# A change to a kernel

A Trainium2 kernel in Tile for eight cores. Each change is traced through the code before it is run; then its result is given, and at the end why.

## The inputs

From the reference program:

~~~python
kernel_name = 'mk_xattn_ffn_d1_seqx_r4_336b1c'
~~~

The reference program's inputs, by name, type and shape, before any split over the cores:

~~~text
x: bfloat16 [8, 256, 256]
ctx_1024: bfloat16 [8, 256, 256]
L0_xattn_W_q: bfloat16 [256, 256]
L0_xattn_W_k: bfloat16 [256, 256]
L0_xattn_W_v: bfloat16 [256, 256]
L0_xattn_b_v: bfloat16 [256]
L0_xattn_W_o: bfloat16 [256, 256]
L0_xattn_b_o: bfloat16 [256]
L0_ffn_wg: bfloat16 [256, 8]
L0_ffn_w1: bfloat16 [8, 256, 1024]
L0_ffn_b1: bfloat16 [8, 1024]
L0_ffn_w2: bfloat16 [8, 1024, 256]
L0_ffn_b2: bfloat16 [8, 256]
~~~

## The kernel

This version passes the check below.

~~~python
import contextlib
import numpy as np
import ml_dtypes
import concourse.bass as bass
from concourse import mybir
BF = mybir.dt.bfloat16
F32 = mybir.dt.float32
ALU = mybir.AluOpType
ACT = mybir.ActivationFunctionType
AX = mybir.AxisListType
R8 = ("core_a", "core_b", "hbm")
NEG = -1.0e30
C_ID, C_N0, C_N1, C_T0, C_T1, C_US, C_ON, C_IO, C_END = 0, 128, 256, 384, 512, 640, 768, 896, 1152
def input_shard_spec():
    return {"x": (R8, None, None), "ctx_1024": (R8, None, None)}
def _tables():
    p = np.arange(128)[:, None]
    f = np.arange(128)[None, :]
    c = np.zeros((128, C_END), np.float32)
    c[:, C_ID:C_ID + 128] = p == f
    strict = np.where(f < p, 0.0, NEG)
    first = strict.copy()
    first[0, 0] = 0.0
    c[:, C_N0:C_N0 + 128] = first
    c[:, C_N1:C_N1 + 128] = strict
    c[:, C_T0:C_T0 + 128] = first.T
    c[:, C_T1:C_T1 + 128] = strict.T
    c[:, C_US:C_US + 128] = p < f
    c[:, C_ON:C_ON + 128] = 1.0
    c[:, C_IO:C_IO + 256] = np.arange(256)[None, :] - 256.0
    rank = np.zeros((8, 128, 16), np.float32)
    for r in range(8):
        rank[r, :, :r] = 1.0
    rank[:, :, 8] = -(p[:, 0] % 32 == 16).astype(np.float32)
    rank[:, :, 9] = 1e-5
    return c.astype(ml_dtypes.bfloat16), rank
def kernel(tc, ins, outs):
    nc = tc.nc
    out = outs[0]
    V, S, G, T = nc.vector, nc.scalar, nc.gpsimd, nc.tensor
    ctab, rtab = _tables()
    ctab = nc.inline_tensor(ctab, "ctab")
    rtab = nc.inline_tensor(rtab, "rtab")
    with contextlib.ExitStack() as es:
        cp = es.enter_context(tc.tile_pool(name="consts", bufs=1))
        wp = es.enter_context(tc.tile_pool(name="weights", bufs=1))
        ap = es.enter_context(tc.tile_pool(name="acts", bufs=1))
        tp = es.enter_context(tc.tile_pool(name="tmp", bufs=2))
        ps = es.enter_context(tc.tile_pool(name="ps", bufs=1, space=bass.MemoryType.PSUM))
        def big(name, shape=(128, 1024), dt=F32):
            return ps.tile(list(shape), dt, tag="w", bufs=3, name=name)
        def one(name, shape=(128, 512), dt=F32):
            return ps.tile(list(shape), dt, tag="q", bufs=2, name=name)
        S.preload_act_table_set("natural_log_exp_and_others")
        zz = cp.tile([128, 512], BF, name="zz")
        wqp = wp.tile([128, 2, 16, 32], BF, name="wqp")
        wkp = wp.tile([128, 2, 16, 32], BF, name="wkp")
        V.memset(zz[:], 0.0)
        G.memset(wkp[:], 0.0)
        V.memset(wqp[:], 0.0)
        warm = big("warm")
        for i in range(8):
            T.matmul(warm[:, 0:512], lhsT=zz[:, 0:128], rhs=zz[:], start=True, stop=True)
        x_sb = ap.tile([128, 2, 256], BF, name="x_sb")
        c_sb = ap.tile([128, 2, 256], BF, name="c_sb")
        ct = cp.tile([128, C_END], BF, name="ct")
        wraw = {n: wp.tile([128, 2, 256], BF, name="w" + n) for n in "qkvo"}
        ld = lambda n: ins["L0_xattn_W_" + n][:, :].rearrange("(k p) f -> p k f", p=128)
        rt = cp.tile([128, 16], F32, name="rt")
        brow = cp.tile([1, 2, 256], BF, name="brow")
        nc.sync.dma_start(out=x_sb[:], in_=ins["x"][0].rearrange("(a p) d -> p a d", p=128))
        nc.scalar.dma_start(out=c_sb[:], in_=ins["ctx_1024"][0].rearrange("(a p) d -> p a d", p=128))
        nc.sync.dma_start(out=ct[:], in_=ctab[:, :])
        nc.scalar.dma_start(out=wraw["k"][:], in_=ld("k"))
        nc.sync.dma_start(out=wraw["q"][:], in_=ld("q"))
        pid = nc.sync.partition_id()
        nc.sync.dma_start(out=rt[:], in_=rtab[bass.ds(pid, 1), :, :].rearrange("o p r -> (o p) r"))
        nc.sync.dma_start(out=wraw["v"][:], in_=ld("v"))
        nc.sync.dma_start(out=brow[:, 0, :], in_=ins["L0_xattn_b_v"][:].unsqueeze(0))
        nc.sync.dma_start(out=brow[:, 1, :], in_=ins["L0_xattn_b_o"][:].unsqueeze(0))
        nc.sync.dma_start(out=wraw["o"][:], in_=ld("o"))
        wg = wp.tile([128, 2, 8], BF, name="wg")
        nc.sync.dma_start(out=wg[:], in_=ins["L0_ffn_wg"][:, :].rearrange("(k p) e -> p k e", p=128))
        b1raw = cp.tile([64, 128], BF, name="b1raw")
        nc.sync.dma_start(out=b1raw[:], in_=ins["L0_ffn_b1"][:, :].rearrange("e (t p) -> (e t) p", p=128))
        b2sb = cp.tile([8, 256], BF, name="b2sb")
        nc.sync.dma_start(out=b2sb[:], in_=ins["L0_ffn_b2"][:, :])
        w1, w2 = [], []
        for e in range(8):
            a = wp.tile([128, 2, 1024], BF, name=f"w1_{e}")
            b = wp.tile([128, 8, 256], BF, name=f"w2_{e}")
            nc.sync.dma_start(out=a[:], in_=ins["L0_ffn_w1"][e].rearrange("(k p) h -> p k h", p=128))
            nc.sync.dma_start(out=b[:], in_=ins["L0_ffn_w2"][e].rearrange("(k p) h -> p k h", p=128))
            w1.append(a)
            w2.append(b)
        ident = ct[:, C_ID:C_ID + 128]
        ones = ct[:, C_ON:C_ON + 128]
        ustrict = ct[:, C_US:C_US + 128]
        krow, eps = rt[:, 8:9], rt[:, 9:10]
        def mask4(c):
            return ct[:, c:c + 128].unsqueeze(1).to_broadcast([128, 4, 128])
        S.copy(out=wkp[:, :, :, 0:16], in_=wraw["k"][:].rearrange("p k (h c) -> p k h c", c=16))
        G.tensor_scalar(out=wqp[:, :, :, 0:16], in0=wraw["q"][:].rearrange("p k (h c) -> p k h c", c=16), scalar1=0.25, scalar2=None, op0=ALU.mult)
        mpad = ap.tile([128, 2, 16, 32], BF, name="mpad")
        G.memset(mpad[:], 0.0)
        va = ap.tile([128, 2, 16, 17], BF, name="va")
        G.memset(va[:, :, :, 16:17], 1.0)
        mskp = ap.tile([128, 2, 2, 8], BF, name="mskp")
        G.memset(mskp[:], 0.0)
        def ln_tile(src, dst, t, nm, eng):
            st = tp.tile([128, 6], F32, name=f"st{nm}{t}", tag="st")
            mv = tp.tile([128, 2], F32, name=f"mv{nm}{t}", tag="mv")
            rs = tp.tile([128, 1], F32, name=f"rs{nm}{t}", tag="rs")
            V.bn_stats(out=st[:], in_=src[:, t, :])
            V.bn_aggr(out=mv[:], in_=st[:])
            S.activation(out=rs[:], in_=mv[:, 1:2], func=ACT.Ln, bias=eps)
            S.activation(out=rs[:], in_=rs[:], func=ACT.Exp, scale=-0.5)
            eng.tensor_scalar(out=dst[:, t, :], in0=src[:, t, :], scalar1=mv[:, 0:1], scalar2=rs[:], op0=ALU.subtract, op1=ALU.mult)
        def transp_t(src, dst, t, eng, nm):
            w = big(f"tp{nm}{t}", (128, 2, 128), BF)
            for k in range(2):
                T.transpose(w[:, k, :], src[:, t, k * 128:(k + 1) * 128], ident)
            eng(dst[:, :, t * 128:(t + 1) * 128], w[:])
        vcopy = lambda o, i: V.tensor_copy(out=o, in_=i)
        scopy = lambda o, i: S.copy(out=o, in_=i)
        cT = ap.tile([128, 2, 256], BF, name="cT")
        xT = ap.tile([128, 2, 256], BF, name="xT")
        xn = ap.tile([128, 2, 256], BF, name="xn")
        for t in range(2):
            transp_t(c_sb, cT, t, scopy, "c")
        for t in range(2):
            ln_tile(x_sb, xn, t, "1", V)
        kps = big("kps")
        kb = ap.tile([128, 4, 256], BF, name="kb")
        for q in range(4):
            for k in range(2):
                T.matmul(kps[:, q * 256:(q + 1) * 256], lhsT=wkp[:, k, 4 * q:4 * q + 4, :].rearrange("p h c -> p (h c)"), rhs=cT[:, k, :], start=(k == 0), stop=(k == 1))
        for hf in range(2):
            S.activation(out=kb[:, 2 * hf:2 * hf + 2, :].rearrange("p q t -> p (q t)"), in_=kps[:, hf * 512:(hf + 1) * 512], func=ACT.Identity, bias=krow)
        for t in range(2):
            transp_t(xn, xT, t, vcopy, "x")
        qps = [one(f"qps{i}", (128, 2, 256)) for i in range(2)]
        qb = ap.tile([128, 4, 256], BF, name="qb")
        for q in range(4):
            for k in range(2):
                T.matmul(qps[q // 2][:, q % 2, :], lhsT=wqp[:, k, 4 * q:4 * q + 4, :].rearrange("p h c -> p (h c)"), rhs=xT[:, k, :], start=(k == 0 and q % 2 == 0), stop=(k == 1), skip_group_check=True)
        for i in range(2):
            V.tensor_copy(out=qb[:, 2 * i:2 * i + 2, :], in_=qps[i][:])
        vps = big("vps")
        for t in range(2):
            o = vps[:, t * 256:(t + 1) * 256]
            T.matmul(o, lhsT=ones[0:1, :], rhs=brow[:, 0, :], start=True, stop=False)
            for k in range(2):
                T.matmul(o, lhsT=cT[:, k, t * 128:(t + 1) * 128], rhs=wraw["v"][:, k, :], start=False, stop=(k == 1))
        S.copy(out=va[:, :, :, 0:16], in_=vps[:, 0:512].rearrange("p (t h c) -> p t h c", t=2, c=16))
        def scores(nm, lhs, rhs, lt, rt_, jp, mask):
            sp = big(nm)
            for q in range(4):
                for j2 in range(2):
                    j = 2 * jp + j2
                    o = j2 * 512 + q * 128
                    T.matmul(sp[:, o:o + 128], lhsT=lhs[32 * j:32 * j + 32, q, lt * 128:(lt + 1) * 128], rhs=rhs[32 * j:32 * j + 32, q, rt_ * 128:(rt_ + 1) * 128], start=(q == 0 or mask is None), stop=(mask is None), skip_group_check=True)
            if mask is not None:
                for j2 in range(2):
                    T.matmul(sp[:, j2 * 512:(j2 + 1) * 512], lhsT=ident, rhs=mask4(mask), start=False, stop=True, skip_group_check=True)
            return sp
        mx4 = mpad[:].rearrange("p t (q j) c -> p t j q c", j=4)
        mtmp = ap.tile([128, 2, 2, 2, 4], F32, name="mtmp")
        qb2 = ap.tile([128, 4, 256], BF, name="qb2")
        pT = ap.tile([128, 3, 16, 128], BF, name="pT")
        def rmax(dst, sp):
            V.tensor_reduce(out=dst, in_=sp[:].rearrange("p (j q i) -> p j q i", j=2, q=4), axis=AX.X, op=ALU.max)
        def addmax(t, jp, eng):
            P = slice(64 * jp, 64 * jp + 64)
            for q in range(4):
                T.matmul(qps[q // 2][P, q % 2, t * 128:(t + 1) * 128], lhsT=mpad[:, t, 4 * q + 2 * jp:4 * q + 2 * jp + 2, :].rearrange("p h c -> p (h c)"), rhs=ident, start=False, stop=True, skip_group_check=True)
            for i in range(2):
                eng(qb2[P, 2 * i:2 * i + 2, t * 128:(t + 1) * 128], qps[i][P, :, t * 128:(t + 1) * 128])
        def expo(sp, blk, jp):
            S.activation(out=pT[:, blk].rearrange("p (q j) i -> p j q i", j=4)[:, 2 * jp:2 * jp + 2], in_=sp[:].rearrange("p (j q i) -> p j q i", j=2, q=4), func=ACT.Exp)
        def smax1(jp):
            for jt in range(2):
                rmax(mtmp[:, jp, jt], scores(f"s1_{jp}{jt}", qb, kb, 1, jt, jp, C_N1 if jt else None))
            V.tensor_tensor(out=mx4[:, 1, 2 * jp:2 * jp + 2, :, 16], in0=mtmp[:, jp, 0], in1=mtmp[:, jp, 1], op=ALU.max)
        def smax0(jp):
            rmax(mx4[:, 0, 2 * jp:2 * jp + 2, :, 16], scores(f"s0_{jp}", qb, kb, 0, 0, jp, C_N0))
        def sexp1(jp):
            expo(scores(f"t1_{jp}", kb, qb2, 0, 1, jp, None), 1, jp)
            expo(scores(f"t2_{jp}", kb, qb2, 1, 1, jp, C_T1), 2, jp)
        def sexp0(jp):
            expo(scores(f"t0_{jp}", kb, qb2, 0, 0, jp, C_T0), 0, jp)
        smax1(0)
        addmax(1, 0, scopy)
        smax1(1)
        sexp1(0)
        addmax(1, 1, scopy)
        smax0(0)
        sexp1(1)
        addmax(0, 0, scopy)
        smax0(1)
        sexp0(0)
        addmax(0, 1, vcopy)
        sexp0(1)
        b1T = cp.tile([128, 64], F32, name="b1T")
        acc = ap.tile([128, 2, 256], F32, name="acc")
        x2 = ap.tile([128, 2, 256], BF, name="x2")
        x2T = ap.tile([128, 2, 256], BF, name="x2T")
        at = ap.tile([128, 2, 256], BF, name="at")
        aT = ap.tile([128, 2, 256], BF, name="aT")
        rden = ap.tile([128, 2, 16], F32, name="rden")
        lg = ap.tile([128, 2, 8], F32, name="lg")
        mx = ap.tile([128, 2, 8], F32, name="mx")
        for t in (1, 0):
            avp = one(f"avp{t}")
            for j in range(4):
                for q in range(4):
                    h = 4 * q + j
                    o = avp[:, h * 17:h * 17 + 17]
                    if t == 0:
                        T.matmul(o, lhsT=pT[:, 0, h, :], rhs=va[:, 0, h, :], start=True, stop=True)
                    else:
                        T.matmul(o, lhsT=pT[:, 1, h, :], rhs=va[:, 0, h, :], start=True, stop=False)
                        T.matmul(o, lhsT=pT[:, 2, h, :], rhs=va[:, 1, h, :], start=False, stop=True)
            av4 = avp[:, 0:272].rearrange("p (h c) -> p h c", c=17)
            V.reciprocal(out=rden[:, t, :], in_=av4[:, :, 16])
            V.tensor_tensor(out=at[:, t].rearrange("p (h c) -> p h c", c=16), in0=av4[:, :, 0:16], in1=rden[:, t, :].unsqueeze(2).to_broadcast([128, 16, 16]), op=ALU.mult)
            transp_t(at, aT, t, scopy, "a")
            op_ = one(f"op{t}", (128, 256))
            T.matmul(op_[:], lhsT=ones[0:1, :], rhs=brow[:, 1, :], start=True, stop=False)
            for k in range(2):
                T.matmul(op_[:], lhsT=aT[:, k, t * 128:(t + 1) * 128], rhs=wraw["o"][:, k, :], start=False, stop=(k == 1))
            V.tensor_tensor(out=acc[:, t], in0=op_[:], in1=x_sb[:, t], op=ALU.add)
            ln_tile(acc, x2, t, "2", V)
            transp_t(x2, x2T, t, vcopy, "y")
            lps = one(f"lps{t}", (128, 8))
            for k in range(2):
                T.matmul(lps[:], lhsT=x2T[:, k, t * 128:(t + 1) * 128], rhs=wg[:, k, :], start=(k == 0), stop=(k == 1))
            V.tensor_copy(out=lg[:, t], in_=lps[:])
            V.max(out=mx[:, t, :], in_=lg[:, t, :])
        bp = big("bp", (128, 64), BF)
        T.transpose(bp[:], b1raw[:], ident[0:64, 0:64])
        S.copy(out=b1T[:], in_=bp[:])
        m12 = ap.tile([128, 2, 8], BF, name="m12")
        msk = ap.tile([128, 2, 2, 8], BF, name="msk")
        V.tensor_tensor(out=m12[:], in0=lg[:], in1=mx[:, :, 1:2].to_broadcast([128, 2, 8]), op=ALU.is_ge)
        cps = big("cps")
        T.matmul(cps[:, 0:16], lhsT=ustrict, rhs=m12[:].rearrange("p t e -> p (t e)"), start=True, stop=False)
        G.tensor_copy(out=mskp[:, 0, 1, :], in_=m12[:, 0, :])
        T.matmul(cps[:, 0:16], lhsT=ones, rhs=mskp[:, 0].rearrange("p t e -> p (t e)"), start=False, stop=True)
        lsel = ap.tile([128, 2, 8], F32, name="lsel")
        V.scalar_tensor_tensor(out=lsel[:], in0=m12[:], scalar=-256.0, in1=cps[:, 0:16].rearrange("p (t e) -> p t e", t=2), op0=ALU.mult, op1=ALU.add)
        pe_ = ap.tile([128, 2, 8, 128], BF, name="pe_")
        for e in range(8):
            for t in range(2):
                V.tensor_scalar(out=pe_[:, t, e, :], in0=ct[:, C_IO:C_IO + 128], scalar1=lsel[:, t, e:e + 1], scalar2=None, op0=ALU.is_equal)
        xd = ap.tile([128, 8, 2, 128], BF, name="xd")
        for eg in range(2):
            dps = big(f"dps{eg}")
            for m in range(2):
                for t in range(2):
                    T.matmul(dps[:, m * 512:(m + 1) * 512], lhsT=x2[:, t, m * 128:(m + 1) * 128], rhs=pe_[:, t, 4 * eg:4 * eg + 4, :].rearrange("p e s -> p (e s)"), start=(t == 0), stop=(t == 1))
            (scopy if eg else vcopy)(xd[:, 4 * eg:4 * eg + 4].rearrange("p e m s -> p m e s"), dps[:].rearrange("p (m e s) -> p m e s", m=2, e=4))
        V.tensor_tensor(out=msk[:, 0], in0=lg[:], in1=mx[:, :, 0:1].to_broadcast([128, 2, 8]), op=ALU.is_ge)
        V.tensor_tensor(out=msk[:, 1], in0=m12[:], in1=msk[:, 0], op=ALU.subtract)
        G.tensor_copy(out=mskp[:, :, 1, :], in_=msk[:, :, 0, :])
        df = ap.tile([128, 2], F32, name="df")
        V.tensor_tensor(out=df[:], in0=mx[:, :, 1], in1=mx[:, :, 0], op=ALU.subtract)
        rr = ap.tile([128, 2, 2], F32, name="rr")
        S.activation(out=rr[:, 1, :], in_=df[:], func=ACT.Exp)
        g1 = ap.tile([128, 2, 2], F32, name="g1")
        V.tensor_scalar(out=rr[:, 0, :], in0=rr[:, 1, :], scalar1=1.0, scalar2=None, op0=ALU.add)
        V.reciprocal(out=g1[:, 0, :], in_=rr[:, 0, :])
        V.tensor_tensor(out=g1[:, 1, :], in0=g1[:, 0, :], in1=rr[:, 1, :], op=ALU.mult)
        cps2 = one("cps2")
        for t in range(2):
            T.matmul(cps2[:, 0:16], lhsT=ones, rhs=msk[:, :, t, :], start=(t == 0), stop=(t == 1))
        cnt = ap.tile([128, 16], F32, name="cnt")
        V.tensor_copy(out=cnt[:], in_=cps2[:, 0:16])
        call = ap.tile([128, 8, 16], F32, name="call")
        with tc.collective(replica_groups=[list(range(8))], shared_outs=[call[:]], sems=1) as cc:
            (recv,) = cc.sems
            inc = cc.remote_dma_broadcast_einops(call[:], cnt[:], remote_sem=recv, repeat="R p f -> S p R f")
            cc.wait_inc(recv, inc, acquire=[call[:]])
        cps3 = one("cps3")
        T.matmul(cps3[:, 0:32], lhsT=ustrict, rhs=msk[:].rearrange("p k t e -> p (k t e)"), start=True, stop=False)
        T.matmul(cps3[:, 0:32], lhsT=ones, rhs=mskp[:].rearrange("p k t e -> p (k t e)"), start=False, stop=True)
        lp = ap.tile([128, 2, 2, 8], F32, name="lp")
        V.tensor_copy(out=lp[:], in_=cps3[:, 0:32].rearrange("p (k t e) -> p k t e", k=2, t=2))
        cw = ap.tile([128, 8, 16], F32, name="cw")
        G.tensor_tensor(out=cw[:], in0=call[:], in1=rt[:, 0:8].unsqueeze(2).to_broadcast([128, 8, 16]), op=ALU.mult)
        base = ap.tile([128, 16], F32, name="base")
        V.tensor_reduce(out=base[:], in_=cw[:].rearrange("p r c -> p c r"), axis=AX.X, op=ALU.add)
        tot = ap.tile([128, 8], F32, name="tot")
        V.tensor_reduce(out=tot[:], in_=call[:, :, 0:8].rearrange("p r c -> p c r"), axis=AX.X, op=ALU.add)
        G.tensor_tensor(out=base[:, 8:16], in0=base[:, 8:16], in1=tot[:], op=ALU.add)
        vld = ap.tile([128, 2, 2, 8], F32, name="vld")
        G.tensor_tensor(out=vld[:], in0=lp[:], in1=base[:].rearrange("p (k e) -> p k e", k=2).unsqueeze(2).to_broadcast([128, 2, 2, 8]), op=ALU.add)
        V.scalar_tensor_tensor(out=vld[:], in0=vld[:], scalar=512.0, in1=msk[:], op0=ALU.is_lt, op1=ALU.mult)
        G.tensor_tensor(out=vld[:], in0=vld[:], in1=g1[:].unsqueeze(3).to_broadcast([128, 2, 2, 8]), op=ALU.mult)
        gate = ap.tile([128, 2, 8], BF, name="gate")
        G.tensor_tensor(out=gate[:], in0=vld[:, 0], in1=vld[:, 1], op=ALU.add)
        ptb = ap.tile([128, 2, 8, 128], BF, name="ptb")
        for t in range(2):
            pps = big(f"pps{t}", (128, 8, 128), BF)
            for e in range(8):
                T.transpose(pps[:, e, :], pe_[:, t, e, :], ident)
            vcopy(ptb[:, t], pps[:])
        gps = big("gps", (128, 512))
        for e in range(8):
            for t in range(2):
                T.matmul(gps[:, e:e + 1], lhsT=pe_[:, t, e, :], rhs=gate[:, t, e:e + 1], start=(t == 0), stop=(t == 1))
        gs = ap.tile([128, 8], F32, name="gs")
        V.tensor_copy(out=gs[:], in_=gps[:, 0:8])
        gtp = big("gtp", (8, 2, 128), BF)
        for t in range(2):
            T.transpose(gtp[:, t, :], gate[:, t, :], ident)
        gT = ap.tile([8, 2, 128], BF, name="gT")
        V.tensor_copy(out=gT[:], in_=gtp[:])
        comb = one("comb", (128, 2, 256))
        for t in range(2):
            T.matmul(comb[:, t, :], lhsT=gT[:, t, :], rhs=b2sb[:], start=(t == 0), stop=False, skip_group_check=True)
        for e in range(8):
            hps = big(f"h{e}")
            hT = tp.tile([128, 8, 128], BF, name=f"hT{e}", tag="hT")
            for ht in range(8):
                for k in range(2):
                    T.matmul(hps[:, ht * 128:(ht + 1) * 128], lhsT=w1[e][:, k, ht * 128:(ht + 1) * 128], rhs=xd[:, e, k, :], start=(k == 0), stop=(k == 1))
            for ht in range(8):
                bias = b1T[:, e * 8 + ht:e * 8 + ht + 1]
                o, i = hT[:, ht, :], hps[:, ht * 128:(ht + 1) * 128]
                if ht < 4:
                    S.activation(out=o, in_=i, func=ACT.Relu, bias=bias)
                else:
                    V.tensor_scalar(out=o, in0=i, scalar1=bias, scalar2=0.0, op0=ALU.add, op1=ALU.max)
            yps = one(f"y{e}", (128, 256))
            for ht in range(8):
                T.matmul(yps[:], lhsT=hT[:, ht, :], rhs=w2[e][:, ht, :], start=(ht == 0), stop=(ht == 7))
            ysb = tp.tile([128, 256], BF, name=f"ysb{e}", tag="ysb")
            S.activation(out=ysb[:], in_=yps[:], func=ACT.Copy, scale=gs[:, e:e + 1])
            for t in range(2):
                T.matmul(comb[:, t, :], lhsT=ptb[:, t, e, :], rhs=ysb[:], start=False, stop=(e == 7), skip_group_check=True)
        fin = ap.tile([128, 2, 256], BF, name="fin")
        every = ap.tile([128, 8, 512], BF, name="every")
        V.tensor_tensor(out=fin[:], in0=comb[:], in1=acc[:], op=ALU.add)
        with tc.collective(replica_groups=[list(range(8))], shared_outs=[every[:]], sems=1) as cc:
            (recv,) = cc.sems
            inc = cc.remote_dma_broadcast_einops(every[:], fin[:].rearrange("p t d -> p (t d)"), remote_sem=recv, repeat="R p f -> S p R f")
            cc.wait_inc(recv, inc, acquire=[every[:]])
        for r in range(8):
            (nc.sync if r % 2 else nc.scalar).dma_start(out=out[r].rearrange("(a p) d -> p a d", p=128), in_=every[:, r].rearrange("p (a d) -> p a d", a=2))
~~~

## The check

Each version is built for the chip and then run in the instruction-level simulator with its race detector on. The run must end, and the outputs must be finite and agree with the reference within bounds. A version can fail by a data race, a semaphore race, a deadlock, NaN or inf, wrong values, a read of memory that it has not written, or a refusal by the build. The simulator fills memory that was never written with NaN and refuses most reads of bytes that still belong to an earlier tile. Tile gives a tile its slot at its first write; tiles of one tag take their slots in the order in which the code first writes them, while other ready work may be reordered; a deadlock over slots is found when the kernel is built. The race detector takes semaphore waits and drains, with what follows from them, as order. Queue order serves between TensorE's matmuls and transposes, except in the row-tile case below; on another engine it does not order a compute instruction's write after an earlier compute instruction's read, whatever the distance. It also counts as data races, when nothing orders them, two engines on one PSUM bank and 32-partition quadrant, reads included; two matmuls from different row tiles of one tiling mode into one bank and quadrant; and two Pool instructions in which different Q7 cores both read or both write the same 16 partitions, the cores being counted from each operand's start partition. A wait on an engine's compute instruction covers its earlier compute instructions. Most reads of SBUF or PSUM bytes last written under another tensor's name are refused, padding included.

## Change 1, to the kernel above

~~~diff
--- before.py
+++ after.py
@@ -5,12 +5,15 @@
 from concourse import mybir
 BF = mybir.dt.bfloat16
 F32 = mybir.dt.float32
+I32 = mybir.dt.int32
+U32 = mybir.dt.uint32
+ET = mybir.EngineType
 ALU = mybir.AluOpType
 ACT = mybir.ActivationFunctionType
 AX = mybir.AxisListType
 R8 = ("core_a", "core_b", "hbm")
 NEG = -1.0e30
-C_ID, C_N0, C_N1, C_T0, C_T1, C_US, C_ON, C_IO, C_END = 0, 128, 256, 384, 512, 640, 768, 896, 1152
+C_ID, C_N0, C_N1, C_T0, C_T1, C_US, C_ON, C_IO, C_E8, C_END = 0, 128, 256, 384, 512, 640, 768, 896, 1408, 1416
 def input_shard_spec():
     return {"x": (R8, None, None), "ctx_1024": (R8, None, None)}
 def _tables():
@@ -27,7 +30,8 @@
     c[:, C_T1:C_T1 + 128] = strict.T
     c[:, C_US:C_US + 128] = p < f
     c[:, C_ON:C_ON + 128] = 1.0
-    c[:, C_IO:C_IO + 256] = np.arange(256)[None, :] - 256.0
+    c[:, C_IO:C_IO + 512] = np.arange(512)[None, :] - 256.0
+    c[:, C_E8:C_E8 + 8] = np.arange(8)[None, :]
     rank = np.zeros((8, 128, 16), np.float32)
     for r in range(8):
         rank[r, :, :r] = 1.0
@@ -46,7 +50,8 @@
         wp = es.enter_context(tc.tile_pool(name="weights", bufs=1))
         ap = es.enter_context(tc.tile_pool(name="acts", bufs=1))
         tp = es.enter_context(tc.tile_pool(name="tmp", bufs=2))
-        ps = es.enter_context(tc.tile_pool(name="ps", bufs=1, space=bass.MemoryType.PSUM))
+        ps1 = contextlib.ExitStack()
+        ps = ps1.enter_context(tc.tile_pool(name="ps", bufs=1, space=bass.MemoryType.PSUM))
         def big(name, shape=(128, 1024), dt=F32):
             return ps.tile(list(shape), dt, tag="w", bufs=3, name=name)
         def one(name, shape=(128, 512), dt=F32):
@@ -210,6 +215,7 @@
         rden = ap.tile([128, 2, 16], F32, name="rden")
         lg = ap.tile([128, 2, 8], F32, name="lg")
         mx = ap.tile([128, 2, 8], F32, name="mx")
+        idx = ap.tile([128, 2, 8], U32, name="idx")
         for t in (1, 0):
             avp = one(f"avp{t}")
             for j in range(4):
@@ -237,32 +243,77 @@
                 T.matmul(lps[:], lhsT=x2T[:, k, t * 128:(t + 1) * 128], rhs=wg[:, k, :], start=(k == 0), stop=(k == 1))
             V.tensor_copy(out=lg[:, t], in_=lps[:])
             V.max(out=mx[:, t, :], in_=lg[:, t, :])
+            V.max_index(out=idx[:, t, :], in_max=mx[:, t, :], in_values=lg[:, t, :])
         bp = big("bp", (128, 64), BF)
         T.transpose(bp[:], b1raw[:], ident[0:64, 0:64])
         S.copy(out=b1T[:], in_=bp[:])
+        b2p = one("b2p", (128, 2, 8), BF)
+        for m in range(2):
+            T.transpose(b2p[:, m, :], b2sb[:, m * 128:(m + 1) * 128], ident[0:8, 0:8])
+        b2T = cp.tile([128, 2, 8], F32, name="b2T")
+        V.tensor_copy(out=b2T[:], in_=b2p[:])
+        ps1.close()
+        ps = es.enter_context(tc.tile_pool(name="ps2", bufs=1, space=bass.MemoryType.PSUM))
+        def bank(name, tag, bufs, shape=(128, 2, 256), dt=F32):
+            return ps.tile(list(shape), dt, tag=tag, bufs=bufs, name=name)
+        e8 = ct[:, C_E8:C_E8 + 8].unsqueeze(1).unsqueeze(1).to_broadcast([128, 2, 2, 8])
+        i4 = idx[:, :, 0:2].rearrange("p t k -> p k t").unsqueeze(3).to_broadcast([128, 2, 2, 8])
+        msk = ap.tile([128, 2, 2, 8], BF, name="msk")
         m12 = ap.tile([128, 2, 8], BF, name="m12")
-        msk = ap.tile([128, 2, 2, 8], BF, name="msk")
-        V.tensor_tensor(out=m12[:], in0=lg[:], in1=mx[:, :, 1:2].to_broadcast([128, 2, 8]), op=ALU.is_ge)
-        cps = big("cps")
-        T.matmul(cps[:, 0:16], lhsT=ustrict, rhs=m12[:].rearrange("p t e -> p (t e)"), start=True, stop=False)
+        cum = ap.tile([128, 2, 2, 8], BF, name="cum")
+        idf = ap.tile([128, 2, 2], F32, name="idf")
+        V.tensor_copy(out=idf[:], in_=idx[:, :, 0:2].rearrange("p t k -> p k t"))
+        i4 = idf[:].unsqueeze(3).to_broadcast([128, 2, 2, 8])
+        V.tensor_tensor(out=msk[:], in0=e8, in1=i4, op=ALU.is_equal)
+        V.tensor_tensor(out=m12[:], in0=msk[:, 0], in1=msk[:, 1], op=ALU.add)
         G.tensor_copy(out=mskp[:, 0, 1, :], in_=m12[:, 0, :])
-        T.matmul(cps[:, 0:16], lhsT=ones, rhs=mskp[:, 0].rearrange("p t e -> p (t e)"), start=False, stop=True)
+        G.tensor_tensor(out=cum[:], in0=e8, in1=i4, op=ALU.is_gt)
+        G.tensor_copy(out=mskp[:, 1, 1, :], in_=msk[:, 1, 0, :])
+        mskq = ap.tile([128, 2, 8], BF, name="mskq")
+        G.memset(mskq[:, 0, :], 0.0)
+        G.tensor_copy(out=mskq[:, 1, :], in_=msk[:, 0, 0, :])
+        ra = bank("ra", "y", 2, (128, 512))
+        cb = bank("cb", "y", 2, (128, 512))
+        for t in range(2):
+            T.matmul(cb[:, 0:8], lhsT=ones, rhs=m12[:, t, :], start=(t == 0), stop=(t == 1))
+        T.matmul(ra[:, 0:16], lhsT=ustrict, rhs=m12[:].rearrange("p t e -> p (t e)"), start=True, stop=False)
+        T.matmul(ra[:, 0:16], lhsT=ones, rhs=mskp[:, 0].rearrange("p t e -> p (t e)"), start=False, stop=True)
+        ni = ap.tile([1, 16], I32, name="ni")
+        V.tensor_scalar(out=ni[:, 0:8], in0=cb[0:1, 0:8], scalar1=1.0, scalar2=None, op0=ALU.max)
         lsel = ap.tile([128, 2, 8], F32, name="lsel")
-        V.scalar_tensor_tensor(out=lsel[:], in0=m12[:], scalar=-256.0, in1=cps[:, 0:16].rearrange("p (t e) -> p t e", t=2), op0=ALU.mult, op1=ALU.add)
-        pe_ = ap.tile([128, 2, 8, 128], BF, name="pe_")
-        for e in range(8):
+        V.scalar_tensor_tensor(out=lsel[:], in0=m12[:], scalar=-256.0, in1=ra[:, 0:16].rearrange("p (t e) -> p t e", t=2), op0=ALU.mult, op1=ALU.add)
+        why = "counts and prefix sums of the 512 local assignments"
+        for eng, et in ((T, ET.PE), (V, ET.DVE), (S, ET.Activation)):
+            _, nv = nc.values_load_multi_w_load_instructions(ni[0:1, 0:8], [et], min_val=1, max_val=256, skip_runtime_bounds_check_because=why)
+            for g in range(2):
+                eng.move_shape([eng.shape_register(4 * g + i) for i in range(4)], [[(1, nv[4 * g + i])] for i in range(4)])
+            if et != ET.PE:
+                for g in range(2):
+                    eng.move_shape([eng.shape_register(8 + 4 * g + i) for i in range(4)], [[(1, nv[4 * g + i]), (256, 2)] for i in range(4)])
+        for k in range(2):
             for t in range(2):
-                V.tensor_scalar(out=pe_[:, t, e, :], in0=ct[:, C_IO:C_IO + 128], scalar1=lsel[:, t, e:e + 1], scalar2=None, op0=ALU.is_equal)
-        xd = ap.tile([128, 8, 2, 128], BF, name="xd")
-        for eg in range(2):
-            dps = big(f"dps{eg}")
-            for m in range(2):
-                for t in range(2):
-                    T.matmul(dps[:, m * 512:(m + 1) * 512], lhsT=x2[:, t, m * 128:(m + 1) * 128], rhs=pe_[:, t, 4 * eg:4 * eg + 4, :].rearrange("p e s -> p (e s)"), start=(t == 0), stop=(t == 1))
-            (scopy if eg else vcopy)(xd[:, 4 * eg:4 * eg + 4].rearrange("p e m s -> p m e s"), dps[:].rearrange("p (m e s) -> p m e s", m=2, e=4))
-        V.tensor_tensor(out=msk[:, 0], in0=lg[:], in1=mx[:, :, 0:1].to_broadcast([128, 2, 8]), op=ALU.is_ge)
-        V.tensor_tensor(out=msk[:, 1], in0=m12[:], in1=msk[:, 0], op=ALU.subtract)
-        G.tensor_copy(out=mskp[:, :, 1, :], in_=msk[:, :, 0, :])
+                T.matmul(cb[:, 8:16], lhsT=ones, rhs=cum[:, k, t, :], start=(k == 0 and t == 0), stop=(k == 1 and t == 1))
+        for t in range(2):
+            T.matmul(cb[:, 16:32], lhsT=ones, rhs=msk[:, :, t, :], start=(t == 0), stop=(t == 1))
+        T.matmul(ra[:, 16:32], lhsT=ustrict, rhs=msk[:, 0].rearrange("p t e -> p (t e)"), start=True, stop=False)
+        T.matmul(ra[:, 16:32], lhsT=ones, rhs=mskq[:].rearrange("p t e -> p (t e)"), start=False, stop=True)
+        T.matmul(ra[:, 32:48], lhsT=ustrict, rhs=msk[:, 1].rearrange("p t e -> p (t e)"), start=True, stop=False)
+        T.matmul(ra[:, 32:48], lhsT=ones, rhs=mskp[:, 1].rearrange("p t e -> p (t e)"), start=False, stop=True)
+        offc = ap.tile([128, 24], F32, name="offc")
+        V.tensor_copy(out=offc[:], in_=cb[:, 8:32])
+        V.tensor_copy(out=ni[:, 8:16], in_=cb[0:1, 8:16])
+        offv = {}
+        for eng, et in ((V, ET.DVE), (S, ET.Activation)):
+            _, offv[et] = nc.values_load_multi_w_load_instructions(ni[0:1, 8:16], [et], min_val=0, max_val=512, skip_runtime_bounds_check_because=why)
+        cnt = ap.tile([128, 16], F32, name="cnt")
+        G.tensor_copy(out=cnt[:], in_=offc[:, 8:24])
+        call = ap.tile([128, 8, 16], F32, name="call")
+        with tc.collective(replica_groups=[list(range(8))], shared_outs=[call[:]], sems=1) as cc:
+            (recv,) = cc.sems
+            inc = cc.remote_dma_broadcast_einops(call[:], cnt[:], remote_sem=recv, repeat="R p f -> S p R f")
+            cc.wait_inc(recv, inc, acquire=[call[:]])
+        lp = ap.tile([128, 2, 2, 8], F32, name="lp")
+        V.tensor_copy(out=lp[:], in_=ra[:, 16:48].rearrange("p (k t e) -> p k t e", k=2, t=2))
         df = ap.tile([128, 2], F32, name="df")
         V.tensor_tensor(out=df[:], in0=mx[:, :, 1], in1=mx[:, :, 0], op=ALU.subtract)
         rr = ap.tile([128, 2, 2], F32, name="rr")
@@ -271,74 +322,101 @@
         V.tensor_scalar(out=rr[:, 0, :], in0=rr[:, 1, :], scalar1=1.0, scalar2=None, op0=ALU.add)
         V.reciprocal(out=g1[:, 0, :], in_=rr[:, 0, :])
         V.tensor_tensor(out=g1[:, 1, :], in0=g1[:, 0, :], in1=rr[:, 1, :], op=ALU.mult)
-        cps2 = one("cps2")
-        for t in range(2):
-            T.matmul(cps2[:, 0:16], lhsT=ones, rhs=msk[:, :, t, :], start=(t == 0), stop=(t == 1))
-        cnt = ap.tile([128, 16], F32, name="cnt")
-        V.tensor_copy(out=cnt[:], in_=cps2[:, 0:16])
-        call = ap.tile([128, 8, 16], F32, name="call")
-        with tc.collective(replica_groups=[list(range(8))], shared_outs=[call[:]], sems=1) as cc:
-            (recv,) = cc.sems
-            inc = cc.remote_dma_broadcast_einops(call[:], cnt[:], remote_sem=recv, repeat="R p f -> S p R f")
-            cc.wait_inc(recv, inc, acquire=[call[:]])
-        cps3 = one("cps3")
-        T.matmul(cps3[:, 0:32], lhsT=ustrict, rhs=msk[:].rearrange("p k t e -> p (k t e)"), start=True, stop=False)
-        T.matmul(cps3[:, 0:32], lhsT=ones, rhs=mskp[:].rearrange("p k t e -> p (k t e)"), start=False, stop=True)
-        lp = ap.tile([128, 2, 2, 8], F32, name="lp")
-        V.tensor_copy(out=lp[:], in_=cps3[:, 0:32].rearrange("p (k t e) -> p k t e", k=2, t=2))
+        prod = ap.tile([128, 2, 2, 2, 8], F32, name="prod")
+        ro = ap.tile([128, 2, 8], F32, name="ro")
+        G.tensor_tensor(out=ro[:], in0=lsel[:], in1=offc[:, 0:8].unsqueeze(1).to_broadcast([128, 2, 8]), op=ALU.add)
+        G.tensor_tensor(out=prod[:, 0], in0=msk[:], in1=ro[:].unsqueeze(1).to_broadcast([128, 2, 2, 8]), op=ALU.mult)
+        slot = ap.tile([128, 2, 2, 2], F32, name="slot")
+        V.tensor_reduce(out=slot[:, 0], in_=prod[:, 0], axis=AX.X, op=ALU.add)
         cw = ap.tile([128, 8, 16], F32, name="cw")
         G.tensor_tensor(out=cw[:], in0=call[:], in1=rt[:, 0:8].unsqueeze(2).to_broadcast([128, 8, 16]), op=ALU.mult)
-        base = ap.tile([128, 16], F32, name="base")
-        V.tensor_reduce(out=base[:], in_=cw[:].rearrange("p r c -> p c r"), axis=AX.X, op=ALU.add)
-        tot = ap.tile([128, 8], F32, name="tot")
-        V.tensor_reduce(out=tot[:], in_=call[:, :, 0:8].rearrange("p r c -> p c r"), axis=AX.X, op=ALU.add)
-        G.tensor_tensor(out=base[:, 8:16], in0=base[:, 8:16], in1=tot[:], op=ALU.add)
-        vld = ap.tile([128, 2, 2, 8], F32, name="vld")
-        G.tensor_tensor(out=vld[:], in0=lp[:], in1=base[:].rearrange("p (k e) -> p k e", k=2).unsqueeze(2).to_broadcast([128, 2, 2, 8]), op=ALU.add)
-        V.scalar_tensor_tensor(out=vld[:], in0=vld[:], scalar=512.0, in1=msk[:], op0=ALU.is_lt, op1=ALU.mult)
-        G.tensor_tensor(out=vld[:], in0=vld[:], in1=g1[:].unsqueeze(3).to_broadcast([128, 2, 2, 8]), op=ALU.mult)
-        gate = ap.tile([128, 2, 8], BF, name="gate")
-        G.tensor_tensor(out=gate[:], in0=vld[:, 0], in1=vld[:, 1], op=ALU.add)
-        ptb = ap.tile([128, 2, 8, 128], BF, name="ptb")
-        for t in range(2):
-            pps = big(f"pps{t}", (128, 8, 128), BF)
+        G.tensor_tensor(out=cw[:, :, 8:16], in0=cw[:, :, 8:16], in1=call[:, :, 0:8], op=ALU.add)
+        for w in (4, 2, 1):
+            G.tensor_tensor(out=cw[:, 0:w], in0=cw[:, 0:w], in1=cw[:, w:2 * w], op=ALU.add)
+        G.tensor_tensor(out=prod[:, 1], in0=lp[:], in1=cw[:, 0].rearrange("p (k e) -> p k e", k=2).unsqueeze(2).to_broadcast([128, 2, 2, 8]), op=ALU.add)
+        G.tensor_tensor(out=prod[:, 1], in0=prod[:, 1], in1=msk[:], op=ALU.mult)
+        for w in (4, 2, 1):
+            G.tensor_tensor(out=prod[:, 1, :, :, 0:w], in0=prod[:, 1, :, :, 0:w], in1=prod[:, 1, :, :, w:2 * w], op=ALU.add)
+        gk = ap.tile([128, 2, 2], F32, name="gk")
+        G.tensor_scalar(out=gk[:], in0=prod[:, 1, :, :, 0], scalar1=512.0, scalar2=None, op0=ALU.is_lt)
+        G.tensor_tensor(out=gk[:], in0=gk[:], in1=g1[:], op=ALU.mult)
+        gm = ap.tile([128, 2, 2, 512], BF, name="gm")
+        for t in range(2):
+            for k in range(2):
+                G.tensor_scalar(out=gm[:, t, k, :], in0=ct[:, C_IO:C_IO + 512], scalar1=slot[:, 0, k, t:t + 1], scalar2=gk[:, k, t:t + 1], op0=ALU.is_equal, op1=ALU.mult)
+        pe_ = ap.tile([128, 2, 8, 256], BF, name="pe_")
+        xd = ap.tile([128, 8, 2, 256], BF, name="xd")
+        yT = ap.tile([128, 2, 768], BF, name="yT")
+        hT = ap.tile([128, 2, 8, 256], BF, name="hT")
+        r1 = lambda eng, a, e: a.shape_from_register(eng.shape_register(e))
+        r2 = lambda eng, a, e: a.shape_from_register(eng.shape_register(8 + e))
+        def onehot(e):
+            for t in range(2):
+                V.tensor_scalar(out=pe_[:, t, e, :], in0=ct[:, C_IO:C_IO + 256], scalar1=lsel[:, t, e:e + 1], scalar2=None, op0=ALU.is_equal)
+        def dispatch(e):
+            d = bank(f"d{e}", "d", 2)
+            for m in range(2):
+                for t in range(2):
+                    T.matmul(r1(T, d[:, m], e), lhsT=x2[:, t, m * 128:(m + 1) * 128], rhs=r1(T, pe_[:, t, e], e), start=(t == 0), stop=(t == 1), skip_group_check=True)
+            if e % 2:
+                S.copy(out=r2(S, xd[:, e], e), in_=r2(S, d[:], e))
+            else:
+                V.tensor_copy(out=r2(V, xd[:, e], e), in_=r2(V, d[:], e))
+        def layer1(e):
+            for hp in range(4):
+                h = bank(f"h{e}_{hp}", "h", 4)
+                for j in range(2):
+                    ht = 2 * hp + j
+                    for k in range(2):
+                        T.matmul(r1(T, h[:, j], e), lhsT=w1[e][:, k, ht * 128:(ht + 1) * 128], rhs=r1(T, xd[:, e, k], e), start=(k == 0), stop=(k == 1), skip_group_check=True)
+                for j in range(2):
+                    ht = 2 * hp + j
+                    bias = b1T[:, e * 8 + ht:e * 8 + ht + 1]
+                    if j:
+                        S.activation(out=r1(S, hT[:, e % 2, ht], e), in_=r1(S, h[:, j], e), func=ACT.Relu, bias=bias)
+                    else:
+                        V.tensor_scalar(out=r1(V, hT[:, e % 2, ht], e), in0=r1(V, h[:, j], e), scalar1=bias, scalar2=0.0, op0=ALU.add, op1=ALU.max)
+        def layer2(e):
+            y = bank(f"y{e}", "y", 2)
+            for m in range(2):
+                for ht in range(8):
+                    T.matmul(r1(T, y[:, m], e), lhsT=w2[e][:, ht, m * 128:(m + 1) * 128], rhs=r1(T, hT[:, e % 2, ht], e), start=(ht == 0), stop=(ht == 7), skip_group_check=True)
+            S.activation(out=yT[:, 0, bass.ds(offv[ET.Activation][e], 256)], in_=y[:, 0], func=ACT.Identity, bias=b2T[:, 0, e:e + 1])
+            V.tensor_scalar(out=yT[:, 1, bass.ds(offv[ET.DVE][e], 256)], in0=y[:, 1], scalar1=b2T[:, 1, e:e + 1], scalar2=None, op0=ALU.add)
+        gT = ap.tile([128, 4, 256], BF, name="gT")
+        def ffn():
+            for e in range(3):
+                onehot(e)
+            dispatch(0)
+            dispatch(1)
+            layer1(0)
             for e in range(8):
-                T.transpose(pps[:, e, :], pe_[:, t, e, :], ident)
-            vcopy(ptb[:, t], pps[:])
-        gps = big("gps", (128, 512))
-        for e in range(8):
+                if e + 3 < 8:
+                    onehot(e + 3)
+                if e + 2 < 8:
+                    dispatch(e + 2)
+                if e + 1 < 8:
+                    layer1(e + 1)
+                layer2(e)
+        with tc.manual_schedule(engines={ET.PE, ET.DVE, ET.Activation}):
+            ffn()
+        for t in range(2):
+            V.tensor_tensor(out=gm[:, t, 0], in0=gm[:, t, 0], in1=gm[:, t, 1], op=ALU.add)
+        gp = bank("gp", "d", 2, (128, 4, 256), BF)
+        for t in range(2):
+            for st in range(4):
+                T.transpose(gp[:, st, t * 128:(t + 1) * 128], gm[:, t, 0, st * 128:(st + 1) * 128], ident)
+        V.tensor_copy(out=gT[:], in_=gp[:])
+        comb = bank("comb", "y", 2)
+        ysl = ap.tile([128, 4, 256], BF, name="ysl")
+        for st in range(4):
+            yp = bank(f"yp{st}", "h", 4, (128, 256), BF)
+            for m in range(2):
+                T.transpose(yp[:, m * 128:(m + 1) * 128], yT[:, m, st * 128:(st + 1) * 128], ident)
+            (scopy if st % 2 else vcopy)(ysl[:, st], yp[:])
+        for st in range(4):
             for t in range(2):
-                T.matmul(gps[:, e:e + 1], lhsT=pe_[:, t, e, :], rhs=gate[:, t, e:e + 1], start=(t == 0), stop=(t == 1))
-        gs = ap.tile([128, 8], F32, name="gs")
-        V.tensor_copy(out=gs[:], in_=gps[:, 0:8])
-        gtp = big("gtp", (8, 2, 128), BF)
-        for t in range(2):
-            T.transpose(gtp[:, t, :], gate[:, t, :], ident)
-        gT = ap.tile([8, 2, 128], BF, name="gT")
-        V.tensor_copy(out=gT[:], in_=gtp[:])
-        comb = one("comb", (128, 2, 256))
-        for t in range(2):
-            T.matmul(comb[:, t, :], lhsT=gT[:, t, :], rhs=b2sb[:], start=(t == 0), stop=False, skip_group_check=True)
-        for e in range(8):
-            hps = big(f"h{e}")
-            hT = tp.tile([128, 8, 128], BF, name=f"hT{e}", tag="hT")
-            for ht in range(8):
-                for k in range(2):
-                    T.matmul(hps[:, ht * 128:(ht + 1) * 128], lhsT=w1[e][:, k, ht * 128:(ht + 1) * 128], rhs=xd[:, e, k, :], start=(k == 0), stop=(k == 1))
-            for ht in range(8):
-                bias = b1T[:, e * 8 + ht:e * 8 + ht + 1]
-                o, i = hT[:, ht, :], hps[:, ht * 128:(ht + 1) * 128]
-                if ht < 4:
-                    S.activation(out=o, in_=i, func=ACT.Relu, bias=bias)
-                else:
-                    V.tensor_scalar(out=o, in0=i, scalar1=bias, scalar2=0.0, op0=ALU.add, op1=ALU.max)
-            yps = one(f"y{e}", (128, 256))
-            for ht in range(8):
-                T.matmul(yps[:], lhsT=hT[:, ht, :], rhs=w2[e][:, ht, :], start=(ht == 0), stop=(ht == 7))
-            ysb = tp.tile([128, 256], BF, name=f"ysb{e}", tag="ysb")
-            S.activation(out=ysb[:], in_=yps[:], func=ACT.Copy, scale=gs[:, e:e + 1])
-            for t in range(2):
-                T.matmul(comb[:, t, :], lhsT=ptb[:, t, e, :], rhs=ysb[:], start=False, stop=(e == 7), skip_group_check=True)
+                T.matmul(comb[:, t, :], lhsT=gT[:, st, t * 128:(t + 1) * 128], rhs=ysl[:, st], start=(st == 0 and t == 0), stop=(st == 3), skip_group_check=True)
         fin = ap.tile([128, 2, 256], BF, name="fin")
         every = ap.tile([128, 8, 512], BF, name="every")
         V.tensor_tensor(out=fin[:], in0=comb[:], in1=acc[:], op=ALU.add)
~~~

### Trace

1. The diff in order.
   - Header: adds I32, U32, ET and `C_E8`; `C_END` becomes 1416. The iota grows to 512 columns and an 8-column row is added.
   - Pools: the first PSUM pool moves to its own stack `ps1`, closed after `b2T`. Pool `ps2` follows, with tags `y` (2), `d` (2) and `h` (4).
   - Router: `idx` from `V.max_index`; `b2p`/`b2T`; masks from indices; `cum`, `mskq`; counts in `ra`, `cb`; `ni` feeds registers and shape registers.
   - Gate path: `prod`, `cw` and `gk` on Pool, `slot` on V, and `gm`.
   - FFN: `pe_`, `xd`, `hT` with 256 columns, extents `n_e` from shape registers; `yT` of 768 columns at register offsets; run under `manual_schedule`.
   - Tail: `gT`, `ysl`, and `comb` combined with transposed `yT`.

2. Constants. `C_IO` = 896 plus 512 ends at 1408, where `C_E8` starts; 1408 + 8 = 1416. The iota holds -256..255, which bf16 represents exactly. Row 0..7 is written before `ct` loads. No gap.

3. PSUM space. `ps1` held tag `w`, 3 tiles of 2 banks, and tag `q`, 2 banks: 8. `ps2` holds 2 + 2 + 4 = 8 tiles of 2048 bytes: 8 banks. The first pool is closed before the second opens, so the space fits. The new tiles lie on banks whose bytes were last written by `ps1` tiles.

4. Index masks. `V.max_index` writes both `idx[:, t, :]`. `idf` casts columns 0:2 to F32, so the second `i4` is F32 and the U32 `i4` is unused. `msk[k, t, e]` is 1 where e equals the index; `m12` is the sum. `mskp` was memset, then its `[0,1]` and `[1,1]` parts are filled; `mskq` has both halves written. Every mask byte has a writer.

5. Counts. `cb[:, 0:8]` gets the expert counts, `cb[:, 8:16]` sums `cum`, i.e. the assignments to experts below e, and `cb[:, 16:32]` the counts per k. Each group ends before the next `start=True` in that bank, so clearing the bits loses no open sum. `ra[:, 0:16]`, `[16:32]` and `[32:48]` likewise run one after another. Prefix for t=1 adds the t=0 total through `ones`. Correct.

6. Slots. A selected token has `lsel` = rank - 256, from -256 to -1; an unselected one has a value of at least 0. `pe_` compares with `C_IO:C_IO+256`, -256..-1, so only selected tokens match. `ro` adds the offset: rank + offset - 256, at most 255, inside the 512-wide iota. An expert count of 0 is clamped to 1, its one-hot column is zero, so no input is unwritten there.

7. Capacity. `cw` is masked by rank, then columns 8:16 receive `call[:, :, 0:8]`, so the tree sum over 8 cores gives the first-choice base plus totals for the second choice. The halving trips 4, 2, 1 touch disjoint halves. `prod[:, 1]` times `msk`, halved over e, leaves the selected position; `is_lt` 512 gates it. All of these Pool operands are SBUF. The values agree with the old formula.

8. Registers. `ni[:, 0:8]` is written by V before its loads, `ni[:, 8:16]` before the second loads. Bounds 1..256 and 0..512 fit. Whether the builder has enough registers is not settled by the printed lines.

9. Dispatch, e = 0, 512 assignments in total over 8 experts, average n = 64. `T.matmul(r1(T, d[:, m], e), ...)` writes n columns of each half of `d0`; m=1 starts after m=0 is complete. The copy reads `r2(V, d[:], e)`: n columns of 2 halves at step 256. Only written columns are read, and `xd` holds n columns per half. Do `pe_` reads stay inside written bytes? `onehot` writes all 256, yes.

10. Layer 1. `h` halves are written over n columns with k=0 then k=1; `r1(S, h[:, j], e)` and `r1(V, ...)` read n columns. One tile's two halves are read by different engines in one bank; Tile orders same-bank pairs across engines, although how `manual_schedule` treats that is not printed. `hT` is written over n columns and read over n.

11. Layer 2. Write: `T.matmul(r1(T, y[:, m], e), ...)`, n columns of each half. Read: `S.activation(out=yT[:, 0, bass.ds(offv[...][e], 256)], in_=y[:, 0], ...)` and `V.tensor_scalar(..., in0=y[:, 1], ...)`. Neither carries `r1`. Does anything write columns n..255 of `y0` first? `bank` only allocates; there is no memset of any `y` tile, and the matmul stops at column n. With n = 64, columns 64..255 of each half are read unwritten.

12. What do those bytes hold at e=0? `y0` is the third tile of tag `y`, so it takes the bank of `ra` or `cb`. Those wrote at most columns 0:48. The rest of the bank was last written under a `ps1` tile's name such as a score tile, or by nobody. For e = 1 the other slot is the same; for e = 2 the bytes past n belong to `y0` or older. A middle trip e = 4 or the last e = 7 repeats it. A full written range needs n = 256, every local token choosing that expert; with 512 assignments at most two experts could have that, so six or more trips read foreign bytes on any input.

13. Would the garbage matter for the value? Each 256-wide write at `off_e` is overwritten from `off_{e+1}` by the next expert, and the last reaches `off_7` + 256, at least 512 since `off_7` = 512 - n7. `yT` columns 0:512 end up right where counts are at least 1; columns past 512 are never read. The design therefore tolerates the junk numerically, but the check refuses the read itself.

14. Tail. `gp` is (128, 4, 256) bf16 = 2048 bytes, one bank; all 8 transposes fill it. Each `yp` tile's 256 columns are written before the copy, and `ysl` fully. `comb` starts once for the bank at st=0, t=0; t=1 finds clear bits and overwrites, as the Trainium skill's PSUM page states for `first_mm`. Clean.

15. Weighing. The build may object to an unseen limit, but nothing printed shows it. The 256-column reads of `y` at register-limited writes are certain on every schedule and come at the first trip of `layer2`, ahead of any output. The forecast is a refused read of bytes that the `y` tile never wrote.

Verdict before the run: it reads memory that it has not written, or goes out of bounds (chance of passing: 9 in 100).

### Result

The version was refused by the build.

~~~text
AssertionError: tensor_tensor on nc.gpsimd: is_gt with in0 dt.bfloat16, in1 dt.float32 and out dt.bfloat16 has no Pool-engine datapath: with a floating-point out the Pool engine runs only pow, or add, subtract and mult on floating-point inputs (neuron-cc: NCC_IBIR766 "the Pool engine only supports pow/add/subtract/mult for float TensorTensor", or NCC_IXCG966 / NCC_IXCG083 when in0 is a 32- or 64-bit integer); use nc.vector.tensor_tensor
~~~

## Trying a fix

The message refuses `is_gt` in a Pool `tensor_tensor` with bf16 in0 and output and float32 in1. That is the `cum` line: `e8` and `cum` are BF, `i4` views `idf` in F32. Pool allows only pow, add, subtract and mult there, so the line moves to V, where `msk` compares the same operands. Other printed Pool `tensor_tensor` lines use add or mult. A draft with that line alone moved was refused with "'ShapeFromRegister' object is not an instance of 'AP'" for `out`. Only `r1` and `r2` make such objects; which instruction refuses is not shown. Plain 256-column operands replace them, and the count registers go. This gives up count-sized extents but keeps 256 slots per expert and packing at register offsets, and fills `y` (steps 11, 12).

~~~diff
--- before.py
+++ after.py
@@ -268,5 +268,5 @@
         V.tensor_tensor(out=m12[:], in0=msk[:, 0], in1=msk[:, 1], op=ALU.add)
         G.tensor_copy(out=mskp[:, 0, 1, :], in_=m12[:, 0, :])
-        G.tensor_tensor(out=cum[:], in0=e8, in1=i4, op=ALU.is_gt)
+        V.tensor_tensor(out=cum[:], in0=e8, in1=i4, op=ALU.is_gt)
         G.tensor_copy(out=mskp[:, 1, 1, :], in_=msk[:, 1, 0, :])
         mskq = ap.tile([128, 2, 8], BF, name="mskq")
@@ -280,15 +280,7 @@
         T.matmul(ra[:, 0:16], lhsT=ones, rhs=mskp[:, 0].rearrange("p t e -> p (t e)"), start=False, stop=True)
         ni = ap.tile([1, 16], I32, name="ni")
-        V.tensor_scalar(out=ni[:, 0:8], in0=cb[0:1, 0:8], scalar1=1.0, scalar2=None, op0=ALU.max)
         lsel = ap.tile([128, 2, 8], F32, name="lsel")
         V.scalar_tensor_tensor(out=lsel[:], in0=m12[:], scalar=-256.0, in1=ra[:, 0:16].rearrange("p (t e) -> p t e", t=2), op0=ALU.mult, op1=ALU.add)
         why = "counts and prefix sums of the 512 local assignments"
-        for eng, et in ((T, ET.PE), (V, ET.DVE), (S, ET.Activation)):
-            _, nv = nc.values_load_multi_w_load_instructions(ni[0:1, 0:8], [et], min_val=1, max_val=256, skip_runtime_bounds_check_because=why)
-            for g in range(2):
-                eng.move_shape([eng.shape_register(4 * g + i) for i in range(4)], [[(1, nv[4 * g + i])] for i in range(4)])
-            if et != ET.PE:
-                for g in range(2):
-                    eng.move_shape([eng.shape_register(8 + 4 * g + i) for i in range(4)], [[(1, nv[4 * g + i]), (256, 2)] for i in range(4)])
         for k in range(2):
             for t in range(2):
@@ -349,6 +341,4 @@
         yT = ap.tile([128, 2, 768], BF, name="yT")
         hT = ap.tile([128, 2, 8, 256], BF, name="hT")
-        r1 = lambda eng, a, e: a.shape_from_register(eng.shape_register(e))
-        r2 = lambda eng, a, e: a.shape_from_register(eng.shape_register(8 + e))
         def onehot(e):
             for t in range(2):
@@ -358,9 +348,9 @@
             for m in range(2):
                 for t in range(2):
-                    T.matmul(r1(T, d[:, m], e), lhsT=x2[:, t, m * 128:(m + 1) * 128], rhs=r1(T, pe_[:, t, e], e), start=(t == 0), stop=(t == 1), skip_group_check=True)
+                    T.matmul(d[:, m], lhsT=x2[:, t, m * 128:(m + 1) * 128], rhs=pe_[:, t, e], start=(t == 0), stop=(t == 1), skip_group_check=True)
             if e % 2:
-                S.copy(out=r2(S, xd[:, e], e), in_=r2(S, d[:], e))
+                S.copy(out=xd[:, e], in_=d[:])
             else:
-                V.tensor_copy(out=r2(V, xd[:, e], e), in_=r2(V, d[:], e))
+                V.tensor_copy(out=xd[:, e], in_=d[:])
         def layer1(e):
             for hp in range(4):
@@ -369,17 +359,17 @@
                     ht = 2 * hp + j
                     for k in range(2):
-                        T.matmul(r1(T, h[:, j], e), lhsT=w1[e][:, k, ht * 128:(ht + 1) * 128], rhs=r1(T, xd[:, e, k], e), start=(k == 0), stop=(k == 1), skip_group_check=True)
+                        T.matmul(h[:, j], lhsT=w1[e][:, k, ht * 128:(ht + 1) * 128], rhs=xd[:, e, k], start=(k == 0), stop=(k == 1), skip_group_check=True)
                 for j in range(2):
                     ht = 2 * hp + j
                     bias = b1T[:, e * 8 + ht:e * 8 + ht + 1]
                     if j:
-                        S.activation(out=r1(S, hT[:, e % 2, ht], e), in_=r1(S, h[:, j], e), func=ACT.Relu, bias=bias)
+                        S.activation(out=hT[:, e % 2, ht], in_=h[:, j], func=ACT.Relu, bias=bias)
                     else:
-                        V.tensor_scalar(out=r1(V, hT[:, e % 2, ht], e), in0=r1(V, h[:, j], e), scalar1=bias, scalar2=0.0, op0=ALU.add, op1=ALU.max)
+                        V.tensor_scalar(out=hT[:, e % 2, ht], in0=h[:, j], scalar1=bias, scalar2=0.0, op0=ALU.add, op1=ALU.max)
         def layer2(e):
             y = bank(f"y{e}", "y", 2)
             for m in range(2):
                 for ht in range(8):
-                    T.matmul(r1(T, y[:, m], e), lhsT=w2[e][:, ht, m * 128:(m + 1) * 128], rhs=r1(T, hT[:, e % 2, ht], e), start=(ht == 0), stop=(ht == 7), skip_group_check=True)
+                    T.matmul(y[:, m], lhsT=w2[e][:, ht, m * 128:(m + 1) * 128], rhs=hT[:, e % 2, ht], start=(ht == 0), stop=(ht == 7), skip_group_check=True)
             S.activation(out=yT[:, 0, bass.ds(offv[ET.Activation][e], 256)], in_=y[:, 0], func=ACT.Identity, bias=b2T[:, 0, e:e + 1])
             V.tensor_scalar(out=yT[:, 1, bass.ds(offv[ET.DVE][e], 256)], in0=y[:, 1], scalar1=b2T[:, 1, e:e + 1], scalar2=None, op0=ALU.add)
~~~

`onehot` writes all 256 columns of `pe_`, so `d`, `xd`, `h`, `hT` and `y` are now full and finite. Each write to `yT` reaches the next expert's offset, and the last ends at most at column 768. No PSUM is added, and fewer registers are used. The new cost is full-width work for every expert. Left open are how the build and detector take register offsets in `yT`, and the order that `manual_schedule` keeps between V and S in one bank. Chance of passing: 66 in 100.

The patched version passed the check.

The run confirms that the patched version, not run on a chip, builds and passes. `is_gt` on V cures the refusal. The patch gives up the count-sized extents, a part of the change, and leaves the two matmuls into `cb[:, 0:8]` with no reader. No printed run tested a hunk alone. The quoted `ShapeFromRegister` message belongs to no printed run, so none shows that `r1` and `r2` had to go.

## Why change 1 failed

The builder's message gives the rule that decides: a Pool `tensor_tensor` with a floating-point output has no comparison. The message names only the engine, the operation and the dtypes, so operands with every byte written do not help.

Before the change the mask comparisons, `is_ge` for `m12` and `msk`, were `V.tensor_tensor` lines, and no Pool `tensor_tensor` compared anything. The Pool comparisons that make `gk` and `gm` are `tensor_scalar`, a different instruction. They stand unchanged in the patched version, which builds.

On a chip. The build refuses this version, so no program exists and nothing reaches a chip.

The trace in hindsight. Step 4 fell short. What it says of writers holds, but it stopped at "Every mask byte has a writer" and never asked whether Pool can execute `is_gt`; it checked bytes and values, not engine and operation. Step 7 tested the Pool operands only for memory ("All of these Pool operands are SBUF"). The printed kernel gave a hint: every `G.tensor_tensor` in it is add or mult, while its `is_ge` comparisons are `V.tensor_tensor`. That is a hint, not the rule, which only the message states.

Steps 11 and 12 named a second fault: `y[:, 0]` and `y[:, 1]` read 256 columns after a write of n. The failing version never ran, and the patched version writes all 256, so no run shows whether that read is refused. Step 15 ranked it first although a build refusal precedes any run. It also called the read certain at the first trip of `layer2`, while step 12 allows up to two experts with n = 256, and e = 0 could be one of them.

To carry over. When a change adds a `tensor_tensor` on Pool with a floating-point output, check its `op`: by the builder's message only pow, or add, subtract and mult on floating-point inputs, are accepted, so a comparison such as `is_gt` is refused.
